# A change to a kernel

A Trainium2 kernel in raw Bass. Each change is traced through the code before it is run; then its result is given, and at the end why.

## The inputs

From the reference program:

~~~python
kernel_name = 'mk_decoder_postln_d2_seqx_r8_5cd9e2'
~~~

The reference program's inputs, by name, type and shape:

~~~text
x: float32 [32, 64, 128]
ctx_1024: float32 [32, 64, 128]
L0_attn_ln1_g: float32 [128]
L0_attn_ln1_b: float32 [128]
L0_attn_ln2_g: float32 [128]
L0_attn_ln2_b: float32 [128]
L0_attn_W1: float32 [128, 512]
L0_attn_b1: float32 [512]
L0_attn_W2: float32 [512, 128]
L0_attn_b2: float32 [128]
L0_xattn_Wq: float32 [128, 128]
L0_xattn_bq: float32 [128]
L0_xattn_Wk: float32 [128, 128]
L0_xattn_bk: float32 [128]
L0_xattn_Wv: float32 [128, 128]
L0_xattn_bv: float32 [128]
L0_xattn_Wo: float32 [128, 128]
L0_xattn_bo: float32 [128]
L0_ffn_wg: float32 [128, 8]
L0_ffn_w1: float32 [8, 128, 512]
L0_ffn_b1: float32 [8, 512]
L0_ffn_w2: float32 [8, 512, 128]
L0_ffn_b2: float32 [8, 128]
L1_attn_W_write: float32 [128, 128]
L1_attn_W_read: float32 [128, 128]
L1_attn_decay: float32 []
L1_attn_log_alpha: float32 []
L1_xattn_w: float32 [128]
L1_xattn_u: float32 [128]
L1_ffn_attention_mask: float32 [4, 1, 512, 512]
L1_ffn_position_ids: int32 [4, 512]
L1_ffn_router_w: float32 [128, 1]
L1_ffn_router_b: float32 [1]
L1_ffn_wq: float32 [128, 128]
L1_ffn_wk: float32 [128, 128]
L1_ffn_wv: float32 [128, 128]
L1_ffn_wo: float32 [128, 128]
L1_ffn_w1: float32 [128, 512]
L1_ffn_w2: float32 [512, 128]
L1_ffn_ln1: float32 [128]
L1_ffn_ln2: float32 [128]
~~~

## The kernel

This version passes the check below. Parts that the changes do not touch are left out, as marked.

~~~python
from contextlib import ExitStack
import numpy as np
import concourse.bass as bass
from concourse import mybir
F32 = mybir.dt.float32
BF16 = mybir.dt.bfloat16
I32 = mybir.dt.int32
U32 = mybir.dt.uint32
ALU = mybir.AluOpType
ACT = mybir.ActivationFunctionType
AX = mybir.AxisListType.X
B, S, D = 32, 64, 128
T = B * S
P = 128
NT = T // P
NQ = NT // 4
# ... lines 17 to 20 left out
E, TOPK = 8, 2
CAP = TOPK * ((T + E - 1) // E)
CT = CAP // P
LN_EPS = 1e-5
# ... lines 25 to 32 left out
def constants():
# ... lines 34 to 76 left out
    first = ("ident", "band", "window", "npad", "pad_ceiling", "head_of_row")
# ... lines 78 to 85 left out
def build(nc, io):
    with ExitStack() as ctx:
# ... lines 88 to 91 left out
        x_tok = sb("x_tok", [NT, D])
        x_side = sb("x_side", [NT, D])
        work = sb("work", [NT, D])
        xT0 = sb("xT0", [T + 1])
        xT = xT0[:, 1:T + 1]
# ... lines 97 to 110 left out
        stats = sb("stats", [NT, 6])
        mv = sb("mv", [NT, 2])
        var_e = sb("var_e", [NT])
        rstd = sb("rstd", [NT])
# ... lines 115 to 119 left out
        rows = sb("rows", [8, D])
# ... lines 121 to 125 left out
        wo = sb("wo", [D])
        wg = sb("wg", [E])
# ... lines 128 to 153 left out
        ROUTE = {"onehot": 0, "logits": 256, "eq": 384, "gate": 512, "tot": 640, "run": 896, "at": 1152, "m0": 1408,
                 "m1": 1424, "c": 1440, "e": 1456, "square": 1472, "twice": 1488, "plus": 1504,
                 "rank": 384, "row_of": 416, "tile_of": 448}
        place = sb("place", [2, E * CT], I32)
        inside = sb("inside", [3, TOPK * NT * CT])
        told_bf = sb("told_bf", [TOPK * NT, CT, 2], BF16)
# ... lines 160 to 165 stand in the diff
        choice_rows = nc.dram_tensor("choice_rows", (TOPK * T + E * CAP, D), F32, kind="Internal").ap()
        def expert_x(e):
            return q_diag[:, 2 * e:2 * e + 2].rearrange("p t g n -> p (t g) n")
        def expert_y(e):
            return probsT[:, e % 2, 0:512].rearrange("p (t d) -> p t d", d=D)
        def fetched(k, t):
            return x_side[:, t] if k == 0 else k_comp[:, t].rearrange("p g s -> p (g s)")
        with_b2 = routing[:, :].rearrange("p (t d) -> p t d", d=D)
        def route(name, n):
            return routing[:, ROUTE[name]:ROUTE[name] + n]
# ... lines 176 to 201 left out
        def masked(q):
            return scratch[:, (q % 2) * 512:(q % 2 + 1) * 512]
# ... lines 204 to 209 left out
        def con_at(name):
            a, n = CONST_AT[name]
            return con[:, a:a + n]
        ident = con_at("ident")
        COL = {"bq": 0, "bk": 2, "b1": 4, "u": 8, "w": 9, "ln1": 10, "ln2": 11, "router": 12, "decay": 13,
               "log_alpha": 14, "router_b": 15, "ln1_g": 16, "ln1_b": 17, "half_alpha": 18, "log_gamma": 19, "ed": 20, "eg": 21,
               "t": 22, "t2": 23, "t3": 24, "bq_scaled": 25, "router_of": 32}
        def col(name, n=1):
# ... lines 218 to 223 stand in the diff
        s_x = sem("s_x")
        s_k_in = [sem(f"keys_in{q}") for q in range(NQ)]
        s_quad_in = [sem(f"quad_in{q}") for q in range(NQ)]
# ... lines 227 to 231 left out
        s_dve = sem("s_dve")
# ... lines 233 to 235 left out
        def names(stage, *what):
            return {n: sem(f"{stage}_{n}") for n in what}
        class Chain:
            def __init__(self, eng, s):
                self.eng, self.s, self.n = eng, s, 0
            def mark(self, ins):
                self.n += 1
                ins.then_inc(self.s, 1)
                return self.n
            def wait(self, n):
                self.eng.wait_ge(self.s, n)
            def __call__(self, ins):
                self.wait(self.mark(ins))
        def end_stage(eng, n):
            eng.drain().then_inc(stage_end, 1)
            eng.wait_ge(stage_end, 4 * n)
        ATT = ("spread", "scores", "shifted", "exp", "transposed", "evacuated", "weighted", "taken", "max", "pad")
        att = {s: names(s, *ATT[:n]) for s, n in (("self", len(ATT) - 2), ("cross", len(ATT)), ("slots", len(ATT) - 2))}
# ... lines 254 to 264 stand in the diff
        s_mh, s_mhT, s_mo = (sem(n) for n in ("moe_h", "moe_hT", "moe_out"))
        s_norm1 = names("norm1", "summed", "shift")
# ... lines 267 to 273 stand in the diff
        s_lin = names("lin", "w", "w_sb", "consts", "one_plus", "scores", "masked", "v", "v_sb", "read", "taken", "gated", "added")
        s_rec = names("rec", "ready", "rates", "exp", "mult", "sum", "tok", "taken", "scan", "exp_k")
        ln["ln6"]["yT_out"] = s_rec["exp"]
        s_sel = names("sel", "rms", "weights", "chosen", "rows", "sel", "half", "half_sb", "gathered", "unselected", "placed")
# ... lines 278 to 288 left out
        def att_spread(pool, s, n, before=None, after=None, mult=nc.gpsimd.tensor_tensor, first=0):
            hm = con_at("head_of_row")[:, None, :, None].to_broadcast([P, 2, HG, S])
            for i in range(first, n):
                if before:
                    before(i)
                if i >= 2:
                    pool.wait_ge(s["scores"], i - 1)
                mult(k_heads[:, i % 2], k_comp[:, i, :, None, :].to_broadcast([P, 2, HG, S]),
                                        hm, ALU.mult).then_inc(s["spread"], 1)
                if after:
                    after(i)
        def att_pe(pe, s, n, mask_lhs, mask_of, seed, have_q=None, have_v=None, beside=None, also=None, emptied=None, turned_first=(), later=None, fill=(0, 0, 0)):
# ... lines 301 to 321 left out
            def turn(i):
                pe.wait_ge(s["exp"], i + 1)
# ... lines 324 to 363 left out
        def att_act(act, s, n, pad, beside=None, also=None, mask=None):
# ... lines 365 to 369 left out
            for i in range(n):
# ... lines 371 to 378 left out
                nc.scalar.activation(probs[:, i % 2], probs[:, i % 2], ACT.Exp).then_inc(s["exp"], 1)
                if mask and i + 2 < n:
                    nc.scalar.copy(bank[:, 2 * (i % 2) + 1, :].rearrange("p (h k) -> p h k", k=S),
                                   con_at(mask)[:, None, :].to_broadcast([P, 8, S])).then_inc(s["seeded"], 1)
# ... lines 383 to 387 left out
        def att_dve(dve, s, n, pad, link, also=None, beside=None):
            def step(i, j):
# ... lines 390 to 421 left out
                if j is not None:
                    link.wait(have_r)
                    nc.vector.tensor_tensor(work[:, j].rearrange("p (h d) -> p h d", d=HD), o_view(j)[:, :, 0:HD],
                                            r[:, :, None].to_broadcast([P, H, HD]), ALU.mult).then_inc(s["taken"], 1)
# ... lines 426 to 431 left out
        def ln_stats(s, t):
            def f(link):
                link(nc.vector.bn_stats(stats[:, t], work[:, t]))
                nc.vector.bn_aggr(mv[:, t], stats[:, t]).then_inc(s["stats"], 1)
            return f
        def ln_apply(dve, s, t, out):
            dve.wait_ge(s["rstd"], s["quads"] + t // 4 + 1)
            return nc.vector.tensor_scalar(out, work[:, t], mv[:, t, 0:1], rstd[:, t:t + 1], ALU.subtract, ALU.mult)
        def ln_dve(dve, s, link, head, tail, lag=8):
            summed, told = {}, {}
            for t in range(NT + lag):
# ... lines 443 to 447 left out
                if 2 <= t <= NT + 1:
                    link.wait(told[t - 2])
                    nc.vector.bn_aggr(mv[:, t - 2], stats[:, t - 2]).then_inc(s["stats"], 1)
                if t >= lag:
                    tail(t - lag)
        def rstd_of(pool, s, q, link, eps=LN_EPS):
            t = 4 * q
            pool.wait_ge(s["stats"], s["tiles"] + t + 4)
            link(nc.gpsimd.tensor_scalar(var_e[:, t:t + 4], mv[:, t:t + 4, 1], eps, None, ALU.add))
            nc.gpsimd.tensor_tensor(rstd[:, t:t + 4], var_e[:, t:t + 4], neg_half[:, t:t + 4], ALU.pow).then_inc(s["rstd"], 1)
        def ln_pool(pool, s, link, eps=LN_EPS):
            for q in range(NQ):
                rstd_of(pool, s, q, link, eps)
        def keep(bk, n):
            for _ in range(n):
                nc.tensor.matmul(bank[:, bk, :], ident_bf[:, :], mask_bf[:, 0, None, :].to_broadcast([P, 8, S]),
                                 start=True, stop=True)
# ... lines 465 to 472 stand in the diff
                pe.wait_ge(s["y"], s["tiles"] + t + 1)
# ... lines 474 to 480 stand in the diff
        LOADS = ((rows[:, :, :], "rows"), (cols[:, 0:18], "cols"), (aw1[:, :], "L0_attn_W1"),
                 (aw2[:, :, :], "L0_attn_W2"), (wq_own, "wq_own"), (wk[:, :], "wk"), (wv[:, :], "wv"),
                 (wo[:, :], "wo"), (wg[:, :], "L0_ffn_wg"), (ctxT[:, :], "ctxT"), (mw1[:, :, :], "mw1"),
                 (mw2[:, :, :, :], "mw2"), (mb1[:, :, :], "mb1"), (mb2[:, :, :], "mb2"),
# ... lines 485 to 491 stand in the diff
        ROUND = 1.5 * 2.0 ** 23
        CON_FIRST = sum(CONST_AT["head_of_row"])
        @block.sync
        def _(sp):
            sp.dma_start(con[:, 0:CON_FIRST], io["const"][:, 0:CON_FIRST]).then_inc(s_con, 16)
            for q in range(NQ):
# ... lines 498 to 500 left out
                if q == 1:
                    sp.dma_start(x_tok[:, :, :], io["x"]).then_inc(s_x, 16)
# ... lines 503 to 506 left out
            sp.dma_start(choice_rows[0:TOPK * T, :].rearrange("(n p) d -> p n d", p=P),
                         hT[:, 0, 0, None, 0:D].to_broadcast([P, TOPK * NT, D])).then_inc(s_moe["zeroed"], 16)
# ... lines 509 to 511 left out
            for q in range(NQ):
                sp.wait_ge(ln["ln4"]["y"], ln["ln4"]["tiles"] + 4 * q + 4)
                sp.dma_start(token_rows[1 + q * 512:1 + (q + 1) * 512, :].rearrange("(n p) d -> p n d", p=P),
                             x_tok[:, 4 * q:4 * q + 4]).then_inc(s_moe["stored"], 16)
# ... lines 516 to 522 left out
            for q in range(NQ):
                sp.wait_ge(s_sel["unselected"], q + 1)
                sp.dma_start(io["out"][:, 4 * q:4 * q + 4], x_side[:, 4 * q:4 * q + 4]).then_inc(s_out, 16)
# ... lines 526 to 529 left out
        def _(pool):
# ... lines 531 to 539 left out
            def norm1(i):
# ... lines 541 to 543 left out
                if 0 <= t < NT:
                    pool.wait_ge(att["self"]["taken"], t + 1)
                    tt(work[:, t], work[:, t], x_tok[:, t], ALU.add).then_inc(s_norm1["summed"], 1)
# ... lines 547 to 552 left out
                if i % 4 == 2 and 0 <= q < NQ:
# ... lines 554 to 556 left out
                    tt(own, own, rows[:, 4:5].to_broadcast([P, 4, D]), ALU.add).then_inc(s_side, 1)
                    link(tt(x_tok[:, 4 * q:4 * q + 4], x_tok[:, 4 * q:4 * q + 4], rows[:, 3:4].to_broadcast([P, 4, D]), ALU.add))
            att_spread(pool, att["self"], NT, keys_here, norm1)
            for i in range(NT, 2 * NT):
                norm1(i)
            for q in range(NQ):
                if q >= 1:
                    rstd_of(pool, ln["ln3"], q - 1, link)
                rstd_of(pool, ln["ln2"], q, link)
                if q == 1:
                    pool.wait_ge(s_k_free, 1)
                if q >= 2:
                    att_spread(pool, att["cross"], q - 1, first=q - 2)
# ... lines 570 to 585 stand in the diff
            def fetch(e):
                for j in range(CT):
                    nc.gpsimd.indirect_dma_start(
# ... lines 589 to 592 left out
            pool.wait_ge(s_r["slots"], 1)
            for e in range(AHEAD):
                fetch(e)
            pool.wait_ge(s_r["slots"], 2)
# ... lines 597 to 607 left out
            def add_first(q):
                pool.wait_ge(s_lin["gated"], q + 1)
                side = x_side[:, 4 * q:4 * q + 4]
                tt(side, side, x_tok[:, 4 * q:4 * q + 4], ALU.add).then_inc(s_lin["added"], 1)
            def rms_of_all(q):
# ... lines 613 to 618 left out
                tt(w_pos[:, 0:2, r], both[:, :, r], neg_half[:, None, r].to_broadcast([P, 2, 4]), ALU.pow).then_inc(s_sel["rms"], 1)
            def unselected(q):
                pool.wait_ge(ln["ln7"]["y"], 4 * q + 4)
# ... lines 622 to 626 left out
            for w in range(NQ + 2):
# ... lines 628 to 635 left out
                if w >= 2:
                    pool.wait_ge(ln["ln7"]["rstd"], w - 1)
# ... lines 638 to 648 left out
            pool.wait_ge(s["stats"], s["tiles"] + NS)
            link(ts(var_e[:, 0:NS], mv[:, 0:NS, 1], LN_EPS, None, ALU.add))
            tt(rstd[:, 0:NS], var_e[:, 0:NS], neg_half[:, 0:NS], ALU.pow).then_inc(s["rstd"], 1)
            pool.wait_ge(s_out, 16 * NQ)
            pool.wait_ge(s_slot["mask"], 1)
            for g in range(NS):
                pool.wait_ge(s["y"], s["tiles"] + g + 1)
# ... lines 656 to 661 left out
        def _(pe):
            mm, tr = nc.tensor.matmul, nc.tensor.transpose
            def cols4(bk, j, n=P):
                return bank[:, bk, j * n:(j + 1) * n]
# ... lines 666 to 668 left out
            def turn_first():
                pe.wait_ge(att["self"]["shifted"], NT - 1)
                ln_pe(pe, ln["ln1"], 0, x_side, 1)
            def hidden_self(q):
                pe.wait_ge(ln["ln1"]["yT_out"], q + 1)
                for f in range(FC):
                    if q >= 1:
                        pe.wait_ge(s_hT, FC * (q - 1) + f + 1)
                    mm(bank[:, f], aw1[:, f * P:(f + 1) * P], xT[:, q * 512:(q + 1) * 512], start=True, stop=True)\
                        .then_inc(s_h, 1)
            def weights_in(k):
                if k == 1:
                    pe.wait_ge(s_w, 16 * N_W)
                    hidden_self(0)
# ... lines 683 to 688 stand in the diff
                for g in (0, 1):
                    for rg, b in RG_B:
                        at = rg * 64 + g * 32
                        last = mm(bank[rows_of(rg, b), bk, g * 256:(g + 1) * 256], w[:, at:at + 32],
                                  sv[:, :, b, :], start=True, stop=True)
                return last
            def keys_values(q):
# ... lines 696 to 699 left out
                for j in range(8):
                    at = (8 * q + j) * S
                    for h in (0, 1):
                        last = mm(bank[h * 64:(h + 1) * 64, 6, j * 64:(j + 1) * 64], ctxT[:, at:at + S],
                                  wv[:, :].rearrange("p (a h e) -> p a h e", h=2, e=HD)[:, :, h], start=True, stop=True)
                last.then_inc(s_kv, 1)
            for q in range(NQ):
                if q >= 1:
                    hidden_self(q)
# ... lines 709 to 719 stand in the diff
                                  start=f == 0, stop=f == FC - 1)
                    last.then_inc(s_o, 1)
                if q == NQ - 2:
                    ln_pe(pe, ln["ln3"], 0, x_tok)
            def half_queries(q, b):
                sv = xT[:, q * 512:(q + 1) * 512].rearrange("p (t b s) -> p t b s", b=2, s=S)
                for g in (0, 1):
                    last = mm(bank[:, QUERY_BANKS[q][b], g * 256:(g + 1) * 256], wq_own[:, 2 * g + b], sv[:, :, b, :],
# ... lines 728 to 734 stand in the diff
            pe.wait_ge(s_k_free, NQ)
            queries(1)
            def late_queries(i):
                if i == 0:
                    pe.wait_ge(s_q_free, 4)
                    ln_pe(pe, ln["ln3"], 2, x_tok)
# ... lines 741 to 744 left out
                if i in LAST_TILES:
                    pe.wait_ge(att["cross"]["taken"], i - 3)
                if i == LAST_TILES[0]:
                    ln_pe(pe, ln["ln3"], 3, x_tok, 6)
                if i in LAST_TILES[1:]:
# ... lines 750 to 756 stand in the diff
                if i % 4 == 0:
                    pe.wait_ge(s_q_free, 2 * (i // 4) + 2)
# ... lines 759 to 769 stand in the diff
                pe.wait_ge(att["cross"]["taken"], 4 * q + 4)
                for j in range(4):
                    last = tr(cols4(q % 2, j), work[:, 4 * q + j], ident)
                last.then_inc(s_oT, 1)
# ... lines 774 to 803 stand in the diff
            mm(steps, earlier_bf, oh, start=True, stop=False)
            mm(steps[:, :, 1:], later_bf, oh[:, :, 0:TOPK * NT - 1], start=False, stop=True).then_inc(s_r["ranks"], 1)
            keep(2, 16)
            for n in range(TOPK * NT):
                if n % 8 == 0:
                    pe.wait_ge(s_r["hot"], n // 8 + 1)
                if n == 16:
                    pe.wait_ge(s_r["exp"], 1)
                last = mm(bank[:, 4, 0:E * 2 * CT], rank_hot[:, n], slot_hot[:, n].rearrange("p e c -> p (e c)"),
                          start=n == 0, stop=n == TOPK * NT - 1)
            last.then_inc(s_r["found"], 1)
            tr(bank[:, 3, 0:P], wcomb[:, P:2 * P], ident).then_inc(s_lin["w"], 1)
            pe.wait_ge(s_lin["w_sb"], 1)
            mm(bank[:, 2, 0:P], wcomb[:, 0:P], wcomb[:, 2 * P:3 * P], start=True, stop=True).then_inc(s_lin["w"], 1)
            pe.wait_ge(s_lin["w_sb"], 2)
            def turn_in(e):
                pe.wait_ge(s_moe_in[e], 16 * CT)
                if e >= 2:
                    pe.wait_ge(s_moe["xT"], e - 1)
# ... lines 823 to 825 left out
            def hidden(e):
                pe.wait_ge(s_moe["xT"], e + 1)
                for f in range(FC):
                    if e >= 1:
                        pe.wait_ge(s_mhT, FC * (e - 1) + f + 1)
                    mm(bank[:, f], mw1[:, e, f * P:(f + 1) * P], probs[:, e % 2, 0:512], start=True, stop=True).then_inc(s_mh, 1)
# ... lines 832 to 859 left out
            def weights(q):
                if q in (1, 3):
                    pe.wait_ge(s_sel["sel"], q)
                pe.wait_ge(ln["ln7"]["yT_out"], q + 1)
# ... lines 864 to 868 left out
            def spread_places(q):
                pe.wait_ge(s_sel["chosen"], 2 * q + 1)
                if q >= 1:
                    pe.wait_ge(s_sel["sel"], q)
                mm(told_bank, con_at("ones")[0:KEEP], row_slots(q), start=True, stop=True).then_inc(s_sel["rows"], 1)
            def gather_rows(q):
                pe.wait_ge(s_sel["sel"], q + 1)
                pe.wait_ge(s_sel["rms"], q + 1)
                tiles = range(4 * q, 4 * q + 4)
# ... lines 878 to 889 left out
            def gather_facts(q):
# ... lines 891 to 900 left out
                pe.wait_ge(s_sel["chosen"], 2 * q + 2)
# ... lines 902 to 907 left out
            def gather_mask(q):
                pe.wait_ge(s_sel["half_sb"], q + 1)
                if q == 0:
                    pe.wait_ge(ln["ln6"]["yT_out"], NQ)
# ... lines 912 to 916 left out
            def sums(q, fill):
                if q >= 1:
                    pe.wait_ge(s_rec["taken"], q)
                keep(6, fill)
                mm(bank[:, 6], ident, x_tok[:, 4 * q:4 * q + 4].rearrange("p t d -> p (t d)"), start=True, stop=True)
                pe.wait_ge(s_rec["mult"], q + 1)
                for j in range(4):
                    at = 512 + j * P
                    mm(cols4(6, j), probs[:, q % 2, at:at + P], ident, start=False, stop=True, skip_group_check=True)
                pe.wait_ge(s_rec["sum"], q + 1)
                for j in range(4):
                    last = mm(cols4(6, j), probs[:, q % 2, j * P:(j + 1) * P], ident, start=False, stop=True, skip_group_check=True)
                last.then_inc(s_rec["tok"], 1)
            def scores_values(q):
                if q >= 1:
# ... lines 932 to 938 stand in the diff
                last.then_inc(s_lin["scores"], 1)
                for j in range(4):
                    at = (4 * q + j) * P
                    last = mm(cols4(1, j), xT[:, at:at + P], wcomb[:, 3 * P:4 * P], start=True, stop=True)
                last.then_inc(s_lin["v"], 1)
            def reads(q):
                if q >= 1:
                    pe.wait_ge(s_lin["taken"], q)
                keep(2, 1)
                pe.wait_ge(s_lin["masked"], q + 1)
# ... lines 949 to 1017 left out
            att_pe(pe, att["slots"], NS, None, None, False, slot_queries,
                   lambda i: pe.wait_ge(s_slot["values"], 1), fill=(0, 3, 10))
            keep(5, 4)
            pe.wait_ge(att["slots"]["taken"], NS)
# ... lines 1022 to 1049 left out
        def _(act):
            link = Chain(act, s_act)
            A, cp = nc.scalar.activation, nc.scalar.copy
            def norm1(t):
                act.wait_ge(s_norm1["shift"], t // 4 + 1)
# ... lines 1055 to 1059 left out
            def turned1(q, other=None):
                act.wait_ge(ln["ln1"]["yT"], q + 1)
                A(xT[:, q * 512:(q + 1) * 512], bank[:, 7 if other is None else other, :], ACT.Identity, bias=col("ln1_b"),
                  scale=col("ln1_g")).then_inc(ln["ln1"]["yT_out"], 1)
# ... lines 1064 to 1109 left out
            def turned_out(q):
                act.wait_ge(s_oT, q + 1)
                if q >= 2:
                    act.wait_ge(s_wo, q - 1)
                cp(masked(q), bank[:, q % 2]).then_inc(s_oTs, 1)
            def norm_act(name, q):
                if (name, q) in SHIFTS:
                    act.wait_ge(s_shift, SHIFTS.index((name, q)) + 1)
                    for t in range(4 * q, 4 * q + 4):
                        A(x_tok[:, t], work[:, t], ACT.Identity, bias=var_e[:, t:t + 1], scale=rstd[:, t:t + 1])\
                            .then_inc(ln[name]["y"], 1)
            att_act(act, att["cross"], NT, True, lambda: turned_out(0), late_queries_out, mask="window")
            for q in range(1, NQ):
# ... lines 1123 to 1135 stand in the diff
            A(col("t3"), col("log_alpha"), ACT.Exp).then_inc(s_lin["consts"], 1)
            A(col("ed"), col("w"), ACT.Exp, scale=-1.0)
            A(col("eg"), col("w"), ACT.Exp).then_inc(s_rec["rates"], 1)
# ... lines 1139 to 1141 left out
            A(decay[:, :], con_at("decay_steps"), ACT.Exp, scale=col("log_gamma")).then_inc(s_lin["consts"], 1)
            act.wait_ge(s_lin["w"], 1)
            cp(wcomb[:, 2 * P:3 * P], bank[:, 3, 0:P]).then_inc(s_lin["w_sb"], 1)
            act.wait_ge(s_lin["w"], 2)
            cp(wcomb[:, 3 * P:4 * P], bank[:, 2, 0:P]).then_inc(s_lin["w_sb"], 1)
            def input_out(e):
# ... lines 1148 to 1150 left out
                cp(probs[:, e % 2, 0:512], bank[:, 6 + e % 2]).then_inc(s_moe["xT"], 1)
# ... lines 1152 to 1171 left out
            def half_out(q):
                act.wait_ge(s_sel["half"], q + 1)
                cp(half_sb(q), bank[:, 2, 0:P]).then_inc(s_sel["half_sb"], 1)
            act.wait_ge(s_r["slots"], 2)
            gate_second(0)
            gate_second(1)
            for w in range(NQ + 2):
# ... lines 1179 to 1183 left out
                if q >= 0:
                    act.wait_ge(s_rec["tok"], q + 1)
                    cp(work[:, 4 * q:4 * q + 4].rearrange("p t d -> p (t d)"), bank[:, 6]).then_inc(s_rec["taken"], 1)
                q = w
                if q < NQ:
# ... lines 1189 to 1191 left out
                    cp(values_sb(q), bank[:, 1]).then_inc(s_lin["v_sb"], 1)
# ... lines 1193 to 1195 left out
                if 0 <= q < NQ:
                    k = bank[:, 4]
                    act.wait_ge(ln["ln6"]["yT"], q + 1)
# ... lines 1199 to 1203 left out
                    A(rec_b(q, 3), k, ACT.Exp, bias=col("u")).then_inc(s_rec["exp"], 1)
# ... lines 1205 to 1213 left out
            cp(hT_flat[:, 256:512], bank[:, 0, 0:NS * P]).then_inc(s_slot["act"], 1)
# ... lines 1215 to 1228 left out
            cp(k_comp[:, 0:NS].rearrange("p t g n -> p (t g n)"), bank[:, 7, 4 * S:]).then_inc(s_slot["keys"], 1)
            att_act(act, att["slots"], NS, False)
            act.wait_ge(s_slot["pe"], 4)
            cp(hT_flat[:, 0:256], bank[:, 7, 0:256]).then_inc(s_slot["act"], 1)
            act.wait_ge(s_slot["pe"], 6)
            cp(hT_flat[:, 256:512], bank[:, 0, 0:256]).then_inc(s_slot["act"], 1)
# ... lines 1235 to 1238 left out
        def _(dve):
            link = Chain(dve, s_dve)
            tt, ts, stt, cp = nc.vector.tensor_tensor, nc.vector.tensor_scalar, nc.vector.scalar_tensor_tensor, nc.vector.tensor_copy
            dve.wait_ge(s_con, 16)
            cp(ident_bf[:, :], ident).then_inc(s_setup, 1)
            a = CONST_AT["band"][0]
            cp(mask_bf[:, :, :].rearrange("p a n -> p (a n)"), con[:, a:a + 2 * S]).then_inc(s_setup, 1)
            s1, told = ln["ln1"], {}
            def norm1(i):
# ... lines 1248 to 1252 left out
                if 0 <= t < NT:
                    link.wait(told[t])
                    nc.vector.bn_aggr(mv[:, t], stats[:, t]).then_inc(s1["stats"], 1)
                q = (i - 12) // 4
                if i % 4 == 0 and 0 <= q < NQ:
                    r = slice(4 * q, 4 * q + 4)
                    dve.wait_ge(s1["rstd"], q + 1)
                    stt(var_e[:, r], mv[:, r, 0], -1.0, rstd[:, r], ALU.mult, ALU.mult).then_inc(s_norm1["shift"], 1)
# ... lines 1261 to 1263 left out
            att_dve(dve, att["self"], NT, False, link, norm1)
            for i in range(NT + 3, NT + 11):
                norm1(i)
# ... lines 1267 to 1272 stand in the diff
                for t in tiles:
                    link.wait(summed[t % 4])
                    n.append(link.mark(nc.vector.bn_stats(stats[:, t], work[:, t])))
                for t in tiles:
                    link.wait(n[t % 4])
                    nc.vector.bn_aggr(mv[:, t], stats[:, t]).then_inc(s["stats"], 1)
            def sum_quad(q):
                tiles = range(4 * q, 4 * q + 4)
                dve.wait_ge(s_side, q + 1)
                dve.wait_ge(s_o, 4 * q + 4)
                told_quad(ln["ln2"], q, [link.mark(tt(work[:, t], bank[:, 4, (t % 4) * P:(t % 4 + 1) * P],
                                                      with_b2[:, t], ALU.add)) for t in tiles])
                dve.wait_ge(ln["ln2"]["stats"], 4 * q + 4)
                return [link.mark(stt(work[:, t], work[:, t], mv[:, t, 0:1], rows[:, 2], ALU.subtract, ALU.mult)) for t in tiles]
            def second_norm(q, centred):
                tiles = range(4 * q, 4 * q + 4)
                dve.wait_ge(ln["ln2"]["rstd"], q + 1)
# ... lines 1290 to 1294 left out
            def third_norm(q):
                if q == 0:
                    dve.wait_ge(s1["y"], NT)
                for t in range(4 * q, 4 * q + 4):
                    ln_apply(dve, ln["ln3"], t, x_tok[:, t]).then_inc(ln["ln3"]["y"], 1)
            def values_out(q):
                dve.wait_ge(s_kv, q + 1)
                for b in (0, 1):
                    r = slice(64 * b, 64 * b + 64)
                    last = tt(v_pair[r, 8 * q:8 * q + 8, :, b * (HD + 1):b * (HD + 1) + HD],
                              bank[r, 6].rearrange("p (j a e) -> p j a e", a=H // 2, e=HD),
                              rows[r, 5].rearrange("p (a h e) -> p a h e", h=2, e=HD)[:, None, :, b]
                              .to_broadcast([64, 8, H // 2, HD]), ALU.add)
# ... lines 1308 to 1313 stand in the diff
                if q < NQ - 1:
                    second_norm(q, centred)
            def last_norms(i):
                if i == 0:
# ... lines 1318 to 1343 stand in the diff
                return ap[:, :, None].to_broadcast([P, NT, E])
            cp(row_index_bf[:, :], con_at("row_index"))
            cp(earlier_bf, con_at("earlier_row"))
            ts(later_bf, con_at("earlier_row"), -1.0, 1.0, ALU.mult, ALU.add)
# ... lines 1348 to 1369 stand in the diff
            dve.wait_ge(s_r["ranks"], 1)
            link(nc.vector.tensor_tensor_scan(run, con_at("scan_carry"), bank[:, 0, 0:256], 0.0, ALU.mult, ALU.add))
            v_at = at.rearrange("p (n e) -> p n e", e=E)
            link(tt(v_at, run.rearrange("p (e n) -> p n e", e=E), chosen_bf[:, :, :], ALU.mult))
            link(nc.vector.tensor_reduce(rank, v_at, AX, ALU.add))
            link(ts(tile_of, rank, 0.5 - P / 2, 1.0 / P, ALU.add, ALU.mult))
            link(ts(tile_of, tile_of, ROUND, ROUND, ALU.add, ALU.subtract))
            stt(row_of, tile_of, float(-P), rank, ALU.mult, ALU.add).then_inc(s_r["rows"], 1)
            held = inside[:, 1].rearrange("p (n j) -> p n j", j=CT)
            link(tt(held, tile_of[:, :, None].to_broadcast([P, n, CT]),
# ... lines 1380 to 1385 stand in the diff
                          told_bf[:, r].rearrange("p n j c -> p n (j c)")[:, :, None, :].to_broadcast([P, 8, E, 2 * CT]), ALU.mult)
                if c < 2:
                    last = tt(rank_hot[:, r], row_index_bf[:, None, :].to_broadcast([P, 8, P]),
                              row_of[:, r, None].to_broadcast([P, 8, P]), ALU.is_equal)
                if c == 3:
                    dve.wait_ge(s_r["rows"], 2)
                    last = ts(rank_hot[:, r], rank_hot[:, r], 0.0, None, ALU.is_equal)
                last.then_inc(s_r["hot"], 1)
            a, late, own = route("tot", E * CT), route("run", E * CT), route("at", E * CT)
            dve.wait_ge(s_r["found"], 1)
            link(nc.vector.tensor_reduce(a, bank[:, 4, 0:E * 2 * CT].rearrange("p (s c) -> p s c", c=2), AX, ALU.add))
            link(ts(late, a, float(T + 1), float(-T), ALU.is_ge, ALU.mult))
# ... lines 1398 to 1403 stand in the diff
            link(tt(route("m1", NT), route("e", NT), route("m0", NT), ALU.mult))
            valid = route("logits", n)
            link(ts(valid, rank, float(CAP), None, ALU.is_lt))
            tt(route("m0", n), route("m0", n), valid, ALU.mult).then_inc(s_r["slots"], 1)
# ... lines 1408 to 1411 left out
            link(tt(decay[:, :], decay[:, :], con_at("causal"), ALU.mult))
# ... lines 1413 to 1424 left out
            for e in range(E):
# ... lines 1426 to 1433 left out
                tt(expert_y(e), bank[:, 4 + e % 2].rearrange("p (t d) -> p t d", d=D),
                   mb2[:, e:e + 1].to_broadcast([P, 4, D]), ALU.add).then_inc(s_moe["out"], 1)
# ... lines 1436 to 1440 left out
            def quad(ap, q):
                return ap[:, 4 * q:4 * q + 4]
            def told(s, q, n=None):
# ... lines 1444 to 1446 left out
                for t in range(4 * q, 4 * q + 4):
                    link.wait(marks[t % 4])
                    nc.vector.bn_aggr(mv[:, t], stats[:, t]).then_inc(s["stats"], 1)
            def norm(name, q):
# ... lines 1451 to 1455 left out
                for t in range(4 * q, 4 * q + 4):
                    ln_apply(dve, s, t, x_tok[:, t]).then_inc(s["y"], 1)
# ... lines 1458 to 1469 left out
            def mask_scores(q):
# ... lines 1471 to 1473 left out
                tt(masked(q).rearrange("p (t n) -> p t n", n=P), bank[:, 0].rearrange("p (t n) -> p t n", n=P),
                   decay[:, None, :].to_broadcast([P, 4, P]), ALU.mult).then_inc(s_lin["masked"], 1)
# ... lines 1476 to 1481 left out
            def recurrence(q):
# ... lines 1483 to 1493 left out
                dve.wait_ge(s_rec["exp"], q + 1)
# ... lines 1495 to 1498 left out
            def choose(q):
# ... lines 1500 to 1504 left out
                tt(split(row_slots(q)), spread3(row_at(q)), split(con_at("row_slots")[0:KEEP]), ALU.mult).then_inc(s_sel["chosen"], 1)
                ts(row_facts(q)[:, KEEP:], row_best(q), row_best(q)[:, KEEP - 1:KEEP], None, ALU.is_gt).then_inc(s_sel["chosen"], 1)
            def select(q):
                dve.wait_ge(s_sel["rows"], q + 1)
                at = 16 * KEEP * q
                tt(sel_pad[:, at:at + 16 * KEEP].rearrange("p (t f c) -> p t f c", f=4, c=2 * KEEP)[:, :, 0::3, :],
                   told_bank.rearrange("p (t f c) -> p t f c", f=2, c=2 * KEEP),
                   con_at("own_pos")[:, None, None, :].to_broadcast([P, 2, 2, 2 * KEEP]), ALU.is_equal).then_inc(s_sel["sel"], 1)
# ... lines 1513 to 1625 left out
            for g in range(NS):
                link.wait(m[g])
                nc.vector.bn_aggr(mv[:, g], stats[:, g]).then_inc(s["stats"], 1)
            dve.wait_ge(s["rstd"], s["quads"] + 1)
            for g in range(NS):
                ts(slot_out[:, g], work[:, g], mv[:, g, 0:1], rstd[:, g:g + 1], ALU.subtract, ALU.mult).then_inc(s["y"], 1)
            end_stage(dve, 1)
def lay_out(i):
# ... lines 1634 to 1650 left out
    a["rows"] = np.tile(np.stack([f(n) for n in ("L0_attn_ln1_g", "L0_attn_ln1_b", "L0_attn_ln2_g", "L0_attn_ln2_b",
                                                 "L0_attn_b2", "L0_xattn_bv", "L0_xattn_bo", "L0_xattn_bo")])[None], (P, 1, 1))
    one = lambda n: np.broadcast_to(f(n).reshape(1, 1), (P, 1))
# ... lines 1654 to 1697 left out
~~~

## The check

Each version is built for the chip and then run in the instruction-level simulator with its race detector on. The run must end, and the outputs must be finite and agree with the reference within bounds. A version can fail by a data race, a semaphore race, a deadlock, NaN or inf, wrong values, a read of memory that it has not written, or a refusal by the build. The simulator fills memory that was never written with NaN and refuses most reads of bytes that still belong to an earlier tile.

## Change 1, to the kernel above

~~~diff
--- before.py
+++ after.py
@@ -160,6 +160,12 @@
         chosen_bf = sb("chosen_bf", [TOPK * NT, E], BF16)
         told_flat = told_bf[:, :, :, :].rearrange("p n j c -> p (n j c)")
         earlier_bf, later_bf = told_flat[:, 0:P], told_flat[:, P:2 * P]
+        PW = P + E
+        inside_flat = inside[:, :, :].rearrange("p a n -> p (a n)")
+        with_x, with_o = inside_flat[:, 0:PW], inside_flat[:, PW:2 * PW]
+        logit_bias = inside_flat[:, 2 * PW:2 * PW + E]
+        wo_turned = told_flat.bitcast(F32)
+        bo_turned = chosen_bf[:, :, :].rearrange("p n e -> p (n e)").bitcast(F32)
         rank_hot = scratch[:, :].bitcast(BF16).rearrange("p (n r) -> p n r", r=P)
         slot_hot = probs[:, 0].bitcast(BF16).rearrange("p (n e c) -> p n e c", e=E, c=2 * CT)
         token_rows = nc.dram_tensor("token_rows", (1 + T, D), F32, kind="Internal").ap()
@@ -218,6 +224,11 @@
             return cols[:, COL[name]:COL[name] + n]
         bank = ctx.enter_context(nc.psum_tensor("bank", [P, 8, 512], F32))
         told_bank = bank[:, 7, 0:S]
+        def projection(q):
+            b = 2 + 2 * (q % 2)
+            return bank[:, b:b + 2, 0:2 * PW].rearrange("p a (t n) -> p a t n", n=PW)
+        def tiles22(ap):
+            return ap.rearrange("p (a t) n -> p a t n", t=2)
         def row_bank(q):
             return bank[0:KEEP, 3 if q == 2 else 7, 0:S]
         s_con = sem("s_con")
@@ -254,11 +265,11 @@
         att["self"]["seeded"], att["cross"]["seeded"] = sem("self_seeded"), sem("cross_seeded")
         LNS = ("stats", "rstd", "y", "yT", "yT_out")
         norm_sems = names("norm", *LNS)
-        ln = {s: {**norm_sems, "tiles": NT * i, "quads": NQ * i}
+        ln = {s: {**norm_sems, "tiles": NT * i, "quads": NQ * i, "turns": NQ * (i - (i > 2))}
               for i, s in enumerate(("ln1", "ln3", "ln4", "ln5", "ln8"))}
-        ln["ln2"] = {**names("norm2", "stats", "rstd"), "tiles": 0, "quads": 0}
-        ln["ln6"] = {**names("ln6", *LNS[:-1]), "tiles": 0, "quads": 0}
-        ln["ln7"] = {**names("ln7", *LNS), "tiles": 0, "quads": 0}
+        ln["ln2"] = {**names("norm2", "stats", "rstd"), "tiles": 0, "quads": 0, "turns": 0}
+        ln["ln6"] = {**names("ln6", *LNS[:-1]), "tiles": 0, "quads": 0, "turns": 0}
+        ln["ln7"] = {**names("ln7", *LNS), "tiles": 0, "quads": 0, "turns": 0}
         ln["ln1"]["banks"] = ln["ln3"]["banks"] = (7,)
         ln["ln5"]["banks"], ln["ln6"]["banks"], ln["ln7"]["banks"] = (3,), (4,), (5,)
         s_h, s_hT, s_o = (sem(n) for n in ("ffn_h", "ffn_hT", "ffn_out"))
@@ -267,7 +278,7 @@
         s_side, s_shift = sem("s_side"), sem("s_shift")
         s_kv, s_q, s_v_free, s_k_free, s_q_free = (sem(n) for n in ("s_kv", "s_q", "s_v_free", "s_k_free", "s_q_free"))
         s_oT, s_oTs, s_wo = sem("s_oT"), sem("s_oTs"), sem("s_wo")
-        s_r = names("route", "logits", "chosen", "ranks", "gap", "exp", "slots", "rows", "hot", "found")
+        s_r = names("route", "logits", "chosen", "ranks", "gap", "exp", "slots", "rows", "hot", "found", "fold", "folded")
         s_moe = names("experts", "zeroed", "stored", "turned", "xT", "out")
         s_moe_in = [sem(f"moe_in{e}") for e in range(E)]
         s_moe_st = [sem(f"moe_placed{i}") for i in (0, 1)]
@@ -465,8 +476,8 @@
         def ln_pe(pe, s, quad, src, other=None, fill=0):
             banks = s.get("banks", (6, 7))
             bk = banks[quad % len(banks)] if other is None else other
-            if s["quads"] + quad >= len(banks):
-                pe.wait_ge(s["yT_out"], s["quads"] + quad + 1 - len(banks))
+            if s["turns"] + quad >= len(banks):
+                pe.wait_ge(s["yT_out"], s["turns"] + quad + 1 - len(banks))
             keep(bk, fill)
             for j in range(4):
                 t = 4 * quad + j
@@ -474,7 +485,7 @@
                 last = nc.tensor.transpose(bank[:, bk, j * P:(j + 1) * P], src[:, t], ident)
             last.then_inc(s["yT"], 1)
         def ln_act(act, s, quad, other=None):
-            act.wait_ge(s["yT"], s["quads"] + quad + 1)
+            act.wait_ge(s["yT"], s["turns"] + quad + 1)
             banks = s.get("banks", (6, 7))
             nc.scalar.copy(xT[:, quad * 512:(quad + 1) * 512],
                            bank[:, banks[quad % len(banks)] if other is None else other, :]).then_inc(s["yT_out"], 1)
@@ -485,7 +496,7 @@
                  (wcomb[:, 0:2 * P], "w_read_write"), (seq_mask[:, :, :], "seq_mask"), (pos_i[:, :], "pos"),
                  (fqkv[:, :], "fqkv"), (fwo[:, :], "L1_ffn_wo"), (fw1[:, :], "L1_ffn_w1"), (fw2[:, :, :], "fw2"))
         N_W = len(LOADS) + 1
-        SHIFTS = [("ln4", 0), ("ln4", 1), ("ln5", 2), ("ln7", 0), ("ln5", 3), ("ln7", 1)]
+        SHIFTS = [("ln4", 0), ("ln4", 1), ("ln4", 2), ("ln4", 3), ("ln5", 2), ("ln7", 0), ("ln5", 3), ("ln7", 1)]
         LAST_BANKS = (5, 6, 7, 4)
         LAST_TILES = (6, 7, 8)
         AHEAD = 4
@@ -570,16 +581,15 @@
             def cross_keys(i):
                 if i % 4 == 0:
                     pool.wait_ge(s_k_free, i // 4 + 1)
-            def add_bo(i):
+            def last_rstd(i):
                 if i == 2:
                     rstd_of(pool, ln["ln3"], NQ - 1, link)
-                q = i - 8
-                if 0 <= q < NQ:
-                    pool.wait_ge(ln["ln3"]["y"], ln["ln3"]["tiles"] + 4 * q + 4)
-                    tt(x_side[:, 4 * q:4 * q + 4], x_tok[:, 4 * q:4 * q + 4], rows[:, 6:7].to_broadcast([P, 4, D]),
-                       ALU.add).then_inc(s_side, 1)
-            att_spread(pool, att["cross"], NT, cross_keys, add_bo, first=2)
-            ln_pool(pool, ln["ln4"], link)
+            att_spread(pool, att["cross"], NT, cross_keys, last_rstd, first=2)
+            for q in range(NQ):
+                if q == NQ - 1:
+                    pool.wait_ge(s_oTs, NQ + 1)
+                    tt(work[:, NT - 4:NT], work[:, NT - 4:NT], rows[:, 6:7].to_broadcast([P, 4, D]), ALU.add).then_inc(s_side, 1)
+                rstd_of(pool, ln["ln4"], q, link)
             pool.wait_ge(s_r["rows"], 1)
             tt(rank_hot[:, 24:32], row_index_bf[:, None, :].to_broadcast([P, 8, P]),
                route("row_of", TOPK * NT)[:, 24:32, None].to_broadcast([P, 8, P]), ALU.subtract).then_inc(s_r["rows"], 1)
@@ -683,6 +693,9 @@
             att_pe(pe, att["self"], NT, ident_bf[:, :], mb(0), True,
                    lambda i: pe.wait_ge(s_q_in[i // 4], 16), lambda i: pe.wait_ge(s_quad_in[i // 4], 16),
                    weights_in, later=turn_first, fill=(8, 2, 8))
+            mm(bank[:, 4, 0:E], con_at("ones"), wg[:, :], start=True, stop=True)
+            tr(bank[:, 4, P:2 * P], wo[:, :], ident)
+            tr(bank[:, 4, 2 * P:3 * P], rows[:, 6], ident).then_inc(s_r["fold"], 1)
             pe.wait_ge(att["self"]["taken"], NT)
             def project(w, src, bk, q):
                 sv = src[:, q * 512:(q + 1) * 512].rearrange("p (t b s) -> p t b s", b=2, s=S)
@@ -709,11 +722,17 @@
                 if q + 1 < NQ:
                     ln_pe(pe, ln["ln1"], q + 1, x_side)
                 keys_values(q)
+                if q == 0:
+                    pe.wait_ge(s_r["folded"], 1)
+                    mm(bank[:, 4, 3 * P:3 * P + E], wo_turned, with_x[:, P:], start=True, stop=True)
+                    mm(bank[:, 4, 3 * P + E:3 * P + 2 * E], bo_turned, with_x[:, P:], start=True, stop=True).then_inc(s_r["fold"], 1)
                 if q == NQ - 1:
                     ln_pe(pe, ln["ln3"], 1, x_tok)
                 pe.wait_ge(s_hT, FC * q + FC)
                 if q >= 1:
                     pe.wait_ge(ln["ln2"]["stats"], 4 * q)
+                else:
+                    pe.wait_ge(s_r["folded"], 2)
                 for j in range(4):
                     for f in range(FC):
                         last = mm(cols4(4, j), hT[:, q % 2, f, j * P:(j + 1) * P], aw2[:, f],
@@ -728,7 +747,7 @@
                               start=True, stop=True)
                 last.then_inc(s_q, 1)
             def queries(q):
-                pe.wait_ge(ln["ln3"]["yT_out"], ln["ln3"]["quads"] + q + 1)
+                pe.wait_ge(ln["ln3"]["yT_out"], ln["ln3"]["turns"] + q + 1)
                 half_queries(q, 0)
                 half_queries(q, 1)
             queries(0)
@@ -750,7 +769,7 @@
                     half_queries(3, i - LAST_TILES[1])
             def last_emptied(i):
                 if i == LAST_TILES[0]:
-                    pe.wait_ge(ln["ln3"]["yT_out"], ln["ln3"]["quads"] + NQ)
+                    pe.wait_ge(ln["ln3"]["yT_out"], ln["ln3"]["turns"] + NQ)
                 else:
                     pe.wait_ge(s_q_free, 2 * (NQ - 1) + i - LAST_TILES[0])
             def cross_queries(i):
@@ -759,11 +778,6 @@
                 if i == 1:
                     pe.wait_ge(s_k_free, NQ)
                     pe.wait_ge(s_v_free, NQ)
-            def logits(q):
-                pe.wait_ge(ln["ln4"]["yT_out"], ln["ln4"]["quads"] + q + 1)
-                for t in range(4 * q, 4 * q + 4):
-                    last = mm(bank[:, 0, t * E:(t + 1) * E], xT[:, t * P:(t + 1) * P], wg[:, :], start=True, stop=True)
-                return last
             def turn_out(q):
                 if q >= 2:
                     pe.wait_ge(s_oTs, q - 1)
@@ -774,30 +788,37 @@
             def project_out(q):
                 pe.wait_ge(s_oTs, q + 1)
                 for j in range(4):
-                    last = mm(cols4(2 + q, j), masked(q)[:, j * P:(j + 1) * P], wo[:, :], start=True, stop=True)
+                    if j % 2:
+                        residual(q, j)
+                    last = mm(projection(q)[:, j // 2, j % 2], masked(q)[:, j * P:(j + 1) * P], with_o, start=False, stop=True)
                 last.then_inc(s_wo, 1)
+            def residual(q, j):
+                t = 4 * q + j
+                mm(projection(q)[:, j // 2, j % 2], xT[:, t * P:(t + 1) * P], with_x, start=True, stop=False)
+            def residuals(q):
+                if q >= 2:
+                    pe.wait_ge(s_r["logits"], q - 1)
+                residual(q, 0)
+                residual(q, 2)
             def beside(k):
                 pe.wait_ge(att["cross"]["shifted"], NT - 1 + k)
                 if k == 0:
                     turn_out(0)
                     turn_out(1)
                 else:
+                    residuals(0)
                     project_out(0)
             att_pe(pe, att["cross"], NT, ident_bf[:, :], mb(1), True, cross_queries, beside=beside,
                    also=late_queries, emptied=last_emptied, turned_first=LAST_TILES)
+            residuals(1)
             project_out(1)
             turn_out(2)
+            residuals(2)
             project_out(2)
             turn_out(3)
+            residuals(3)
             project_out(3)
-            for q in range(NQ):
-                ln_pe(pe, ln["ln4"], q, x_tok, fill=(2, 2, 3, 3)[q])
-                if q == 0:
-                    pe.wait_ge(s_oTs, NQ)
-                else:
-                    logits(q - 1)
-            logits(NQ - 1).then_inc(s_r["logits"], 1)
-            keep(2, 12)
+            keep(6, 16)
             pe.wait_ge(s_r["chosen"], 1)
             steps = bank[:, 0, 0:256].rearrange("p (e n) -> p e n", e=E)
             oh = chosen_bf[:, :, :].rearrange("p n e -> p e n")
@@ -932,7 +953,7 @@
                     pe.wait_ge(s_lin["masked"], q)
                     pe.wait_ge(s_lin["v_sb"], q)
                 keep(0, 2)
-                pe.wait_ge(ln["ln5"]["yT_out"], ln["ln5"]["quads"] + q + 1)
+                pe.wait_ge(ln["ln5"]["yT_out"], ln["ln5"]["turns"] + q + 1)
                 for j in range(4):
                     at = (4 * q + j) * P
                     last = mm(cols4(0, j), xT0[:, at:at + P], xT[:, at:at + P], start=True, stop=True)
@@ -1123,13 +1144,15 @@
                 turned_out(q)
             norm_act("ln4", 0)
             norm_act("ln4", 1)
-            for q in range(NQ):
-                ln_act(act, ln["ln4"], q)
+            act.wait_ge(s_r["logits"], NQ)
+            cp(tiles22(work[:, NT - 4:NT]), projection(NQ - 1)[:, :, :, 0:P]).then_inc(s_oTs, 1)
+            norm_act("ln4", 2)
             act.wait_ge(s_r["rows"], 1)
             for n in range(16, 24):
                 off = link.mark(A(rank_hot[:, n], row_index_bf[:, :], ACT.Square, bias=route("row_of", TOPK * NT)[:, n:n + 1], scale=-1.0))
             link.wait(off)
             A(rank_hot[:, 16:24], rank_hot[:, 16:24], ACT.Relu, bias=con_at("ones")[:, 0:1], scale=-1.0).then_inc(s_r["exp"], 1)
+            norm_act("ln4", 3)
             act.wait_ge(s_r["gap"], 1)
             A(route("e", NT), route("e", NT), ACT.Exp).then_inc(s_r["exp"], 1)
             link(A(col("t"), col("decay"), ACT.Exp, scale=-1.0))
@@ -1267,6 +1290,12 @@
             for b in (0, 1):
                 at = COL["bq_scaled"] + 2 * b
                 ts(cols[:, at:at + 2], cols[:, 0:2], con_at("own_half")[:, b:b + 1], HD ** -0.5, ALU.mult, ALU.mult)
+            dve.wait_ge(s_r["fold"], 1)
+            stt(with_x[:, P:], bank[:, 4, 0:E], -1.0 / P, wg[:, :], ALU.mult, ALU.add)
+            cp(wo_turned, bank[:, 4, P:2 * P])
+            cp(bo_turned, bank[:, 4, 2 * P:3 * P]).then_inc(s_r["folded"], 1)
+            cp(with_x[:, 0:P], ident)
+            cp(with_o[:, 0:P], wo[:, :])
             def told_quad(s, q, summed):
                 tiles = range(4 * q, 4 * q + 4)
                 n = []
@@ -1308,6 +1337,10 @@
                 last.then_inc(s_v_free, 1)
             for q in range(NQ):
                 values_out(q)
+                if q == 0:
+                    dve.wait_ge(s_r["fold"], 2)
+                    cp(with_o[:, P:], bank[:, 4, 3 * P:3 * P + E])
+                    cp(logit_bias, bank[:, 4, 3 * P + E:3 * P + 2 * E]).then_inc(s_r["folded"], 1)
                 centred = sum_quad(q)
                 if q >= 1:
                     third_norm(q - 1)
@@ -1318,26 +1351,24 @@
                     second_norm(NQ - 1, centred)
                 if i == 2:
                     third_norm(NQ - 1)
+            bo4 = rows[:, 6:7].to_broadcast([P, 4, D])
+            def logits(q):
+                lq = route("logits", NT * E).rearrange("p (t e) -> p t e", e=E)[:, 4 * q:4 * q + 4]
+                return tt(tiles22(lq), projection(q)[:, :, :, P:], tiles22(logit_bias[:, None, :].to_broadcast([P, 4, E])), ALU.add)
             def projected(q):
                 r = slice(4 * q, 4 * q + 4)
                 dve.wait_ge(s_wo, q + 1)
-                dve.wait_ge(s_side, NQ + q + 1)
-                n = link.mark(tt(work[:, r], bank[:, 2 + q].rearrange("p (t n) -> p t n", n=P), x_side[:, r], ALU.add))
+                n = link.mark(tt(tiles22(work[:, r]), projection(q)[:, :, :, 0:P], tiles22(bo4), ALU.add))
+                logits(q).then_inc(s_r["logits"], 1)
                 told_quad(ln["ln4"], q, [n] * 4)
             att_dve(dve, att["cross"], NT, True, link, last_norms, beside=lambda: projected(0))
             def shift(s, q):
                 r = slice(4 * q, 4 * q + 4)
                 dve.wait_ge(s["rstd"], s["quads"] + q + 1)
                 stt(var_e[:, r], mv[:, r, 0], -1.0, rstd[:, r], ALU.mult, ALU.mult).then_inc(s_shift, 1)
-            for q in range(1, NQ + 1):
-                if q < NQ:
-                    projected(q)
-                if q <= 2:
-                    shift(ln["ln4"], q - 1)
-                    continue
-                dve.wait_ge(ln["ln4"]["y"], ln["ln4"]["tiles"] + 8)
-                for t in range(4 * q - 4, 4 * q):
-                    ln_apply(dve, ln["ln4"], t, x_tok[:, t]).then_inc(ln["ln4"]["y"], 1)
+            for q in (1, 2):
+                projected(q)
+                shift(ln["ln4"], q - 1)
             def v3(name):
                 return route(name, NT * E).rearrange("p (t e) -> p t e", e=E)
             def over_e(ap):
@@ -1348,22 +1379,24 @@
             lg, eq = v3("logits"), v3("eq")
             first = con_at("first_choice")[:, None, :].to_broadcast([P, NT, E])
             one = chosen_bf[:, :, :].rearrange("p (k t) e -> p k t e", k=2)
-            dve.wait_ge(s_r["logits"], 1)
-            seen = bank[:, 0, 0:NT * E].rearrange("p (t e) -> p t e", e=E)
+            shift(ln["ln4"], 2)
+            dve.wait_ge(s_wo, NQ)
+            logits(NQ - 1).then_inc(s_r["logits"], 1)
+            dve.wait_ge(s_r["logits"], NQ)
             for k in (0, 1):
                 m, c = route("m%d" % k, NT), route("c", NT)
-                link(nc.vector.tensor_reduce(m, seen, AX, ALU.max))
-                link(tt(eq, seen, over_e(m), ALU.is_equal))
+                link(nc.vector.tensor_reduce(m, lg, AX, ALU.max))
+                link(tt(eq, lg, over_e(m), ALU.is_equal))
                 link(tt(eq, eq, first, ALU.mult))
                 link(nc.vector.tensor_reduce(c, eq, AX, ALU.max))
                 last = tt(one[:, k], eq, over_e(c), ALU.is_equal)
                 if k == 0:
                     link(last)
-                    link(stt(lg, one[:, 0], -3e38, seen, ALU.mult, ALU.add))
-                    seen = lg
+                    link(stt(lg, one[:, 0], -3e38, lg, ALU.mult, ALU.add))
                 else:
                     last.then_inc(s_r["chosen"], 1)
-            tt(route("e", NT), route("m1", NT), route("m0", NT), ALU.subtract).then_inc(s_r["gap"], 1)
+            dve.wait_ge(s_side, NQ + 1)
+            told_quad(ln["ln4"], NQ - 1, [link.n] * 4)
             n = TOPK * NT
             run, at = route("run", 256), route("at", 256)
             rank, row_of, tile_of = route("rank", n), route("row_of", n), route("tile_of", n)
@@ -1380,6 +1413,7 @@
                     con_at("slot_tile")[:, None, :].to_broadcast([P, n, CT]), ALU.is_equal))
             ts(told_bf[:, :, :, 0], held, con_at("row_from_1"), None, ALU.mult)
             link(tt(told_bf[:, :, :, 1], held, con_at("pair_base")[:, :, None].to_broadcast([P, n, CT]), ALU.mult))
+            shift(ln["ln4"], 3)
             for c in range(n // 8):
                 r = slice(8 * c, 8 * c + 8)
                 last = tt(slot_hot[:, r], chosen_bf[:, r, :, None].to_broadcast([P, 8, E, 2 * CT]),
@@ -1398,6 +1432,8 @@
             tt(place[:, 0], late, a, ALU.add).then_inc(s_r["slots"], 1)
             link(stt(own, a, 1.0, con_at("spare"), ALU.is_lt, ALU.mult))
             stt(place[:, 1], a, -1.0, own, ALU.add, ALU.add)
+            link(tt(route("e", NT), route("m1", NT), route("m0", NT), ALU.subtract))
+            tt(route("e", NT), route("e", NT), rstd[:, :], ALU.mult).then_inc(s_r["gap"], 1)
             dve.wait_ge(s_r["exp"], 2)
             link(ts(route("m0", NT), route("e", NT), 1.0, None, ALU.add))
             link(nc.vector.reciprocal(route("m0", NT), route("m0", NT)))
~~~

### Trace

**Step 1. The diff in order.**
- `inside`, `told_bf` and `chosen_bf` get early aliases: `with_x`, `with_o`, `logit_bias`, `wo_turned`, `bo_turned`.
- `projection(q)` maps to banks 2,3 (q even) or 4,5 (q odd), 272 columns each.
- A `"turns"` offset replaces `"quads"` for `yT`/`yT_out`; ln4 no longer takes turns.
- `s_r` gains `fold` and `folded`. `SHIFTS` gains ("ln4",2) and ("ln4",3).
- Pool loses `add_bo`; it adds bo into `work` for quad 3.
- PE gains fold matmuls in bank 4 and residual matmuls; ln4 transposes and old logits go; the filler moves to bank 6.
- ACT copies quad 3 from PSUM and normalises all of ln4.
- DVE builds the folds, adds logits per quad, and scales the gap by `rstd`.

**Step 2. Sizes of the aliases.** CAP = 512 and CT = 4, so `inside` has 3·128 = 384 columns; 2·136 + 8 = 280 fits. `told_flat` holds 32·4·2 = 256 bf16 = 128 fp32; `chosen_bf` holds 32·8 = 256 bf16 = 128 fp32. Two tiles of 136 columns take 1088 bytes of a 2 KiB bank, so no matmul crosses a bank.

**Step 3. Is the algebra right?** `mm(bank[:, 4, 0:E], con_at("ones"), wg)` gives column sums; the `stt` with `-1.0 / P` makes wg minus its column mean. Then w·wgc equals (w − mean w)·wg, so true logits are rstd times this. rstd is positive, so argmax and the second choice hold, and `tt(e, e, rstd)` restores the gap. `wo_turned.T @ wgc` is wo·wgc. `rows[:, 6]`, identical on every partition, transposes to bo in each column, giving bo·wgc on every partition. Residual xT.T @ [I | wgc] gives x and x·wgc. The sums match the removed form x + bo + projection.

**Step 4. First writers of the fold inputs.** `wg`, `wo` and `rows` stand in `LOADS`; PE has passed `s_w` ≥ 16·`N_W` in `weights_in`. `N_W` is `len(LOADS) + 1`; the extra load is presumably the rest of `con`, where "ones" lies, but its issuing line is left out. DVE waits `fold` ≥ 1, so it inherits that. PE reads `with_x[:, P:]`, `wo_turned` and `bo_turned` after `folded` ≥ 1, on the third DVE write. `with_o` is complete before `folded` = 2, and PE waits that at q == 0.

**Step 5. Bank 4 around the folds.** DVE reads bank 4 columns 0:384; PE's next printed write there waits `folded` 1, and the FFN output waits `folded` 2, after both copies out of 3P:3P+16. Those waits close the collision. The first fold matmul, however, follows `att_pe` before `pe.wait_ge(att["self"]["taken"], NT)`. Do attention readers still use bank 4? The bank choice is left out. Printed hints: scores use 0–3; the late work at i = 6 enters bank 6 after `taken` ≥ 3, which frees tile 2, fitting outputs in 6 + i%2. Transposes would then sit in 4 and 5, evacuated before the final weighted matmul. `keep(5, 4)` before the slots' `taken` wait agrees. No printed line opens a race.

**Step 6. Fold deadlock?** PE issues fold 1 without needing DVE's folds; DVE reaches `fold` ≥ 1 after norm1. PE runs `keys_values(0)`, then waits `folded` 1, which DVE gives; DVE's `values_out(0)` waits `s_kv` 1, already issued; then `fold` 2 comes. The chain advances.

**Step 7. The has_written bits.** Per bank, order is residual(q,0) start, project j=0 accumulate, residual(q,1) start, project j=1 accumulate. The Trainium skill's PSUM page says a start clears the bits of the whole bank, not data. Clearing them at residual(q,1) harms only an unfinished group, and j=0 is finished. `residuals` opens only j = 0 and j = 2, in different banks. Had all four been opened first, sums would be lost; `if j % 2: residual(q, j)` avoids that.

**Step 8. Bank reuse.** q=0: banks 2,3 after `shifted` ≥ 16, so the last scores are read. q=1: banks 4,5 just after `att_pe`, with no wait of its own; as in step 5. q=2 waits `logits` ≥ 1, which follows DVE's `work` read of the same banks in its queue. q=3 waits `logits` ≥ 2. `keep(6, 16)` follows `turn_out(3)`, which waited `taken` 16. `keep(2, 16)` comes after `chosen`, so DVE is through with banks 2,3. Bank 4 is rewritten after `hot` ≥ 1, which follows `s_side` 5, hence the ACT copy.

**Step 9. Quad 3's route.** DVE waits `s_wo` 4, logits(3) makes `logits` 4; ACT then copies banks 4,5 into `work[12:16]` (PE's transposes of it are finished, since `s_wo` is 4) and makes `s_oTs` 5; Pool adds bo and makes `s_side` 4 + 1 = 5; DVE runs `told_quad`; Pool gives rstd; DVE shifts; ACT normalises. DVE and ACT reads of banks 4,5 are ordered by `logits` ≥ `NQ`. PE's highest `s_oTs` wait is 4, which only the four `turned_out` copies can meet first.

**Step 10. Waits in a circle?** ACT waits `rows` 1 before norm_act("ln4", 3). DVE reaches `rows` after `ranks`, which needs `chosen`, signalled before DVE's `s_side` wait. Pool waits `rows` only after its fourth rstd. DVE's shift(3) needs that rstd alone. `gap` comes after shift(3), and ACT waits `gap` afterwards. No circle.

**Step 11. Counts.** `s_shift`: ln4 0,1,2,3 give 1..4, matching `SHIFTS`. `turns`: ln1 0, ln3 4, ln5 8, ln8 12, equal to the remaining transposes. Any left-out line still using `quads` with `yT` cannot be judged. All sixteen ln4 `y` come from ACT; DVE passes `exp` 2 before ln5, so the y increments stay ordered.

**Step 12. Lifetimes.** `routing` also holds `with_b2`, last read in `sum_quad(3)`, before `projected(0)` on the same queue. m0 and m1 sit at 1408–1440; run, at and tot end at 1408, so the late gap reads intact values. `held` overwrites `with_x`/`with_o` only after `ranks`, behind every projection on PE. xT's ln3 values survive, since ln4 no longer writes xT.

**Step 13. Operands.** Each DVE add has one PSUM input; outputs and biases split into three free dimensions; ACT's copy reads PSUM into SBUF. Pool touches only `work` and `rows`.

**Step 14. Weighing.** No fault was followed to a failure. The riskiest new access is residuals(1) into banks 4,5 straight after `att_pe`; no printed line fully closes it, but the `taken` ≥ i − 3 pattern places the outputs in 6,7. For quad 3, `act.wait_ge(s_r["logits"], NQ)` closes the shared read. The forecast is a pass.

Verdict before the run: it passes the check (chance of passing: 81 in 100).

### Result

The version passed the check. It also gave the right result on a Trainium2 chip.

## Why change 1 passed

A near version failed with a data race:

~~~text
PsumBankConflict: PSUM bank conflict (core 0): DVE READ(bank) and the earlier Activation READ(bank) both use PSUM bank 4, partitions 0-31, and nothing orders them: the earlier instruction is Activation instruction #185 and engine DVE is only synchronized with Activation instructions through #176.
Prior Instruction I-3582 : ACT TensorCopy wait:S[s_wo]>=4 out=[dt.float32@work_set+1536:[[2048, 128], [1, 512]]] in=[dt.float32@bank_set+2048:[[4096, 128], [512, 2], [136, 2], [1, 128]]]  update:S[s_oTs]++1
[cut]
~~~

From that version to this one (the hunks that bear on the fault; one other is left out):

~~~diff
--- before.py
+++ after.py
@@ -789,14 +789,16 @@
                 pe.wait_ge(s_oTs, q + 1)
                 for j in range(4):
-                    last = mm(projection(q)[:, j // 2, j % 2], masked(q)[:, j * P:(j + 1) * P], with_o, start=False, stop=True,
-                              skip_group_check=True)
+                    if j % 2:
+                        residual(q, j)
+                    last = mm(projection(q)[:, j // 2, j % 2], masked(q)[:, j * P:(j + 1) * P], with_o, start=False, stop=True)
                 last.then_inc(s_wo, 1)
-            def residual(q):
+            def residual(q, j):
+                t = 4 * q + j
+                mm(projection(q)[:, j // 2, j % 2], xT[:, t * P:(t + 1) * P], with_x, start=True, stop=False)
+            def residuals(q):
                 if q >= 2:
                     pe.wait_ge(s_r["logits"], q - 1)
-                for j in range(4):
-                    t = 4 * q + j
-                    mm(projection(q)[:, j // 2, j % 2], xT[:, t * P:(t + 1) * P], with_x, start=True, stop=False,
-                       skip_group_check=True)
+                residual(q, 0)
+                residual(q, 2)
             def beside(k):
                 pe.wait_ge(att["cross"]["shifted"], NT - 1 + k)
@@ -1143,5 +1145,5 @@
             norm_act("ln4", 0)
             norm_act("ln4", 1)
-            act.wait_ge(s_wo, NQ)
+            act.wait_ge(s_r["logits"], NQ)
             cp(tiles22(work[:, NT - 4:NT]), projection(NQ - 1)[:, :, :, 0:P]).then_inc(s_oTs, 1)
             norm_act("ln4", 2)
@@ -1380,5 +1382,6 @@
             shift(ln["ln4"], 2)
             dve.wait_ge(s_wo, NQ)
-            link(logits(NQ - 1))
+            logits(NQ - 1).then_inc(s_r["logits"], 1)
+            dve.wait_ge(s_r["logits"], NQ)
             for k in (0, 1):
                 m, c = route("m%d" % k, NT), route("c", NT)
~~~

The near version broke at quad 3's projection. `projection(NQ - 1)` lies in PSUM banks 4 and 5, and two engines read it: DVE in `logits(NQ - 1)`, ACT in the copy to `work[:, NT - 4:NT]`.

In the near version both waited only for `s_wo` at 4 (`act.wait_ge(s_wo, NQ)`, `dve.wait_ge(s_wo, NQ)`), so nothing ordered the two reads. The message names ACT's copy, I-3582 with `wait:S[s_wo]>=4`, and a DVE read of bank 4; the DVE instruction is cut, and is likely `logits(NQ - 1)`.

Here DVE ends that read with `.then_inc(s_r["logits"], 1)`, and ACT waits `act.wait_ge(s_r["logits"], NQ)`, a count of 4 that only this fourth increment completes. The rule is in the message and on the Trainium skill's PSUM page: two engines on one bank and quadrant collide, reads against reads included.

The near code held a second fault that its run did not report: it opened all four residual tiles with `start=True`, two to a bank. By the PSUM page, the second start clears the first's bits, so `start=False` would overwrite that residual. Now `if j % 2: residual(q, j)` opens the odd tile after its neighbour is finished.

The trace in hindsight. The forecast was right. Step 9 decided it: it follows both readers of banks 4 and 5 and closes them with `logits` ≥ `NQ`, the line the near version lacked. Step 7 also found the has_written hazard that the near version carried. Step 4 rested on a left-out load ("presumably"), and step 5 on left-out attention banks: placing the transposes in 4 and 5 was a guess. The pass shows that the race detector met no conflict for the early fold matmul or for `residuals(1)`; the chip's right result agrees, though the left-out lines that order them remain unseen.

To carry over. When a change makes a second engine read a PSUM bank that another engine also reads, check that one engine's wait is met only by the other's finished read, and not merely by the matmul that filled the bank.
